# A change to a kernel

A Trainium2 kernel in raw Bass. Each change is traced through the code before it is run; then its result is given, and at the end why.

## The inputs

From the reference program:

~~~python
kernel_name = 'mk_gnn_ffn_d1_gnn_r8_33d9b1'
~~~

The reference program's inputs, by name, type and shape:

~~~text
x: float32 [6250, 512]
src: int32 [106250]
dst: int32 [106250]
L0_gnn_W_l: float32 [512, 512]
L0_gnn_b_l: float32 [512]
L0_gnn_W_r: float32 [512, 512]
L0_gnn_gamma: float32 [512]
L0_gnn_beta: float32 [512]
L0_ffn_Wg1: float32 [512, 16]
L0_ffn_bg1: float32 [16]
L0_ffn_Wg2: float32 [16, 8]
L0_ffn_bg2: float32 [8]
L0_ffn_W1: float32 [8, 512, 256]
L0_ffn_b1: float32 [8, 256]
L0_ffn_g1: float32 [8, 256]
L0_ffn_be1: float32 [8, 256]
L0_ffn_W2: float32 [8, 256, 256]
L0_ffn_b2: float32 [8, 256]
L0_ffn_g2: float32 [8, 256]
L0_ffn_be2: float32 [8, 256]
L0_ffn_W3: float32 [8, 256, 512]
L0_ffn_b3: float32 [8, 512]
~~~

## The kernel

This version passes the check below. Parts that the changes do not touch are left out, as marked.

~~~python
from contextlib import ExitStack
import concourse.bass as bass
from concourse import mybir
P = 128
N, D, H, E = 6250, 512, 256, 8
EDGES = 106250
G = 2 * E
TILES = -(-N // P)
LAST = N - (TILES - 1) * P
NPAD = TILES * P
KD, KH = D // P, H // P
ETILES = -(-EDGES // P)
# ... lines 13 to 19 left out
EPS = 1e-5
TABLE = 1024.0
# ... lines 22 to 24 left out
    def sb(name, shape, dt):
        return stage.enter_context(nc.sbuf_tensor(name, shape, dt))
    def pb(name, shape, dt):
        return stage.enter_context(nc.psum_tensor(name, shape, dt))
    def sem(name):
        return stage.enter_context(nc.semaphore(name))
    return sb, pb, sem
def wait_apart(eng, met, k, signal, value):
    if not isinstance(value, int):
        value = eng.snap(value)
    eng.wait_ge(met, k)
    eng.wait_ge(signal, value)
def build(nc, x, src_t, dst_t, dst_r, wl_t, wr_t, bl_b, gamma_t, beta_t, wall, wg1, bg1_b,
          bias_rows, row_mask, sel_in, wg2b, g1_t, be1_t, g2_t, be2_t, out):
    f32, f32r, f16, i32 = mybir.dt.float32, mybir.dt.float32r, mybir.dt.float16, mybir.dt.int32
    u32, bf16 = mybir.dt.uint32, mybir.dt.bfloat16
    ALU, ACT, AX = mybir.AluOpType, mybir.ActivationFunctionType, mybir.AxisListType
    with ExitStack() as whole:
# ... lines 43 to 48 stand in the diff
        s_const = sem("s_const")
        s_ident = sem("s_ident")
        bnmv = sb("bnmv", [P, KD, 2], f32)
        with ExitStack() as graph:
            sb, pb, sem = places(nc, graph)
            stats = sb("stats", [P, KD, TILES, 6], f32)
            one16 = sb("one16", [P, 2], f16)
            zero16 = sb("zero16", [P, D], f16)
# ... lines 57 to 64 left out
            with ExitStack() as stage:
                sb, pb, sem = places(nc, stage)
                NX = 4
                GROUPS = TILES // NX
# ... lines 69 to 71 left out
                mv = sb("mv", [P, 2 * NX, 2], f32)
                var_s = sb("var_s", [P, 2 * NX], f32)
                mhalf = sb("mhalf", [P, NX], f32)
# ... lines 75 to 79 left out
                s_lst, s_mv, s_var, s_r, s_xs, s_hi, s_lo = (
                    sem(f"s_t_{n}") for n in ("lst", "mv", "var", "r", "xs", "hi", "lo"))
# ... lines 82 to 115 left out
                def size(g):
                    return 1 if fixed(g) and g == GROUPS else NX
# ... lines 118 to 159 left out
                    def power(g, w):
                        n = size(g)
                        pool.wait_ge(s_var, g + 1)
                        nc.gpsimd.tensor_tensor(rstd[:, w * NX:w * NX + n], var_s[:, w * NX:w * NX + n],
                                                mhalf[:, 0:n], ALU.pow).then_inc(s_r, 1)
# ... lines 165 to 177 left out
                def _(dve):
# ... lines 179 to 196 left out
                    def step(g, w, i):
                        more = not fixed(g) or g < GROUPS
# ... lines 199 to 203 left out
                        for u in range(size(g)):
                            if not fixed(g) or g > 0:
                                dve.wait_ge(s_lo, g * NX + u - NX + 1)
                            nc.vector.tensor_scalar(xs[:, u, :], xin[:, w * NX + u, :],
                                                    mv[:, w * NX + u, 0:1], rstd[:, w * NX + u:w * NX + u + 1],
                                                    ALU.subtract, ALU.mult).then_inc(s_xs, 1)
# ... lines 210 to 218 left out
                    nc.vector.tensor_reduce(dmin[:, :], drf[:, :, :], AX.X, ALU.min).then_inc(s_bd, 1)
                    nc.vector.tensor_reduce(dmax[:, :], drf[:, :, :], AX.X, ALU.max).then_inc(s_bd, 1)
                    dve.wait_ge(s_bd, 4)
                    for c in range(ECHUNKS):
# ... lines 223 to 226 left out
                        nc.vector.scalar_tensor_tensor(out=rel[:, :], in0=topn[:, :],
                                                       scalar=dmin[:, c:c + 1], in1=rel0[:, :],
                                                       op0=ALU.is_ge, op1=ALU.mult).then_inc(s_bd, 1)
                        dve.wait_ge(s_bd, n + 2)
                        for j, score in enumerate((etp1, etneg)):
                            nc.vector.scalar_tensor_tensor(out=ends[:, j, :], in0=rel[:, :],
                                                           scalar=score[:, c:c + 1], in1=ends[:, j, :],
                                                           op0=ALU.mult, op1=ALU.max).then_inc(s_bd, 1)
# ... lines 235 to 259 left out
            with ExitStack() as stage:
                sb, pb, sem = places(nc, stage)
                idx = sb("idx", [P, 2 * AHEAD, SET], i32)
                rows = sb("rows", [P, 2 * AHEAD, SET, 2 * D], f16)
                hot = sb("hot", [P, 2 * AHEAD, SET, P], f16)
                cden = sb("cden", [P, 2], f32)
# ... lines 266 to 271 stand in the diff
                hs = sb("hs", [P, 2, D], f32)
                agg = [pb(f"agg{v}", [P, D], f32) for v in range(2)]
                cnt = [pb(f"cnt{v}", [P, D], f32) for v in range(2)]
                ps_m = pb("ps_m", [P, KD, P], f32)
                ps_x = pb("ps_x", [P, 2 * KD, P], f16)
# ... lines 277 to 280 left out
                s_got = [sem(f"s_got{q}") for q in range(2 * AHEAD)]
                s_used = sem("s_used")
# ... lines 283 to 290 stand in the diff
                    with eng.Fori(1, TILES // 2 - 1) as i:
                        body(i * 2 + 1, i, 1)
                        body(i * 2 + 2, i + 1, 0)
                    for t in range(TILES - 2, TILES + 2):
# ... lines 295 to 300 stand in the diff
                        self.groups = eng.alloc_register(name + "_groups")
                        self.last = [eng.alloc_register(f"{name}_last{q}") for q in range(2 * AHEAD)]
                        self.arrived = [eng.alloc_register(f"{name}_arrived{q}")
                                        for q in range(2 * AHEAD * arrivals)]
                        for r in (self.groups, *self.last):
# ... lines 306 to 308 left out
                    def over_groups(self, t, v, group):
                        eng = self.eng
                        first = eng.value_load(first_t[0:1, bass.ds(t, 1)], min_val=0, max_val=ETILES - 1)
# ... lines 312 to 322 left out
                        with eng.Fori(first, end, AHEAD * SET) as e:
# ... lines 324 to 326 left out
                def _(sp):
                    sets = Sets(sp, "sp")
                    def sources(e, end, q, free, g):
                        sp.wait_ge(s_used, free)
                        sp.dma_start(idx[:, q, :], src_t[:, bass.ds(e + LEAD, SET)]).then_inc(s_idx[q], 16)
                    def step(t, i, v):
# ... lines 333 to 340 stand in the diff
                    def gather(e, end, q, free, g):
                        def rows_of(k):
                            pool.indirect_dma_start(
                                rows[:, q, k, :], None, table,
                                bass.IndirectOffsetOnAxis(idx[:, q, k:k + 1], axis=0),
# ... lines 346 to 365 left out
                def _(dve):
                    sets = Sets(dve, "dve")
                    def hots(t, v):
                        def one_hot(e, end, q, free, g):
                            dve.wait_ge(s_used, free)
                            for k in range(SET):
                                last = nc.vector.tensor_scalar(hot[:, q, k, :], iota_j[:, :],
                                                               dstc[:, bass.ds(e + k, 1)],
                                                               negb[:, bass.ds(t, 1)],
                                                               ALU.subtract, ALU.is_equal)
                            last.then_inc(s_hot, 1)
                        sets.over_groups(t, v, one_hot)
                    hots(0, 0)
                    def step(t, i, v):
                        w = 1 - v
                        if there(t):
                            dve.wait_ge(s_agg, t + 1)
                            nc.vector.tensor_scalar(cden[:, v:v + 1], cnt[v][:, 0:1], 1.0, TABLE,
                                                    ALU.max, ALU.mult).then_inc(s_cden, 1)
                            dve.wait_ge(s_cden, t + 1)
# ... lines 386 to 391 stand in the diff
                                dve.wait_ge(s_hst[w], 16 * (i if v == 1 else i - 1))
                                dve.wait_ge(s_tht, t - 2)
# ... lines 394 to 399 stand in the diff
                                                    ).then_inc(s_mlo, 1)
                        if there(t - 2):
                            dve.wait_ge(s_tht, t - 1)
                            n = LAST if isinstance(t, int) and t == TILES + 1 else P
                            for b in range(KD):
                                nc.vector.bn_stats(stats[:, b, bass.ds(t - 2, 1), :], ps_ht[:, b, 0:n]
# ... lines 406 to 408 left out
                    for b in range(KD):
                        nc.vector.bn_aggr(bnmv[:, b, :], stats[:, b, :, :])
# ... lines 411 to 419 stand in the diff
                            act.wait_ge(s_rcnt, t + 1)
                            nc.scalar.activation(mean[:, v, :], agg[v][:, :], ACT.Copy,
                                                 scale=rcnt[:, v:v + 1]).then_inc(s_mean, 1)
                            act.wait_ge(s_trx, t + 1)
                            nc.scalar.activation(x_hl[:, :, :], ps_x[:, :, :], ACT.Copy, scale=1.0 / TABLE
# ... lines 425 to 427 left out
                        if there(t - 1):
# ... lines 429 to 434 stand in the diff
                    pe.sem_inc(s_used, 1)
                    sets = Sets(pe, "pe", True)
                    def gather(t, v):
                        def add(q, k):
# ... lines 439 to 473 left out
                    def linear(t):
# ... lines 475 to 482 left out
                        for b in range(KD):
                            for a, w in ((m_hi, w_hi), (m_hi, w_lo), (m_lo, w_hi)):
                                last = nc.tensor.matmul(ps_h[:, :], a[:, b, :], w[:, 0, b, :],
                                                        start=False, stop=(b == KD - 1 and a is m_lo))
                        last.then_inc(s_h, 1)
                    def turn(t, i, v):
                        pe.wait_ge(s_xt[v], 16 * (i + 1))
                        for b in range(2 * KD):
                            last = nc.tensor.transpose(ps_x[:, b, :], xt[:, v, b * P:(b + 1) * P],
                                                       ident16[:, :])
                        last.then_inc(s_trx, 1)
                        pe.wait_ge(s_mean, t + 1)
                        for b in range(KD):
                            last = nc.tensor.transpose(ps_m[:, b, :], mean[:, v, b * P:(b + 1) * P],
# ... lines 497 to 516 left out
        sb, pb, sem = places(nc, whole)
# ... lines 518 to 527 left out
        g1, be1, g2, be2 = (sb(n, [P, E * KH], f32) for n in ("g1", "be1", "g2", "be2"))
        with ExitStack() as stage:
# ... lines 530 to 583 left out
            def _(dve):
# ... lines 585 to 588 left out
                nc.vector.tensor_tensor(bsc[:, 0, :], small[:, 0:KD], gb[:, 0, :], ALU.mult).then_inc(s_k, 1)
                dve.wait_ge(s_k, 1)
                nc.vector.tensor_tensor(mh[:, :], bsc[:, 0, :], bnmv[:, :, 0], ALU.mult).then_inc(s_k, 1)
                dve.wait_ge(s_k, 2)
                nc.vector.tensor_tensor(bsc[:, 1, :], gb[:, 1, :], mh[:, :], ALU.subtract).then_inc(s_k, 1)
                dve.wait_ge(s_k, 3)
                for j in range(2):
                    for b in range(KD):
                        nc.vector.tensor_scalar(diag[:, j, b, :], ident[:, :], bsc[:, j, b:b + 1], None,
                                                ALU.mult).then_inc(s_diag, 1)
# ... lines 599 to 608 left out
                nc.vector.scalar_tensor_tensor(out=bias_hl[:, :], in0=bd[:, :], scalar=rmask[:, 1:2],
                                               in1=bh2[:, :], op0=ALU.mult, op1=ALU.add).then_inc(s_k, 1)
# ... lines 611 to 619 left out
            def _(pe):
                pe.wait_ge(s_diag, 2 * KD)
                for j in range(2):
                    for b in range(KD):
                        last = nc.tensor.matmul(ps_row[j][:, b * P:(b + 1) * P], ones32[:, :],
                                                diag[:, j, b, :], start=True, stop=True)
                    last.then_inc(s_row, 1)
        with ExitStack() as stage:
            sb, pb, sem = places(nc, stage)
            PAIRS = E // 2
# ... lines 630 to 636 stand in the diff
            z = [sb(f"z{y}", [P, W], f32) for y in range(2)]
            gel = [sb(f"gel{y}", [P, 4, P], f32) for y in range(2)]
            a_hi = [sb(f"a_hi{y}", [P, 4, P], f32r) for y in range(2)]
# ... lines 640 to 658 stand in the diff
            ps_2 = pb("ps_2", [P, W], f32)
            ps_t = [pb(f"ps_t{y}", [P, 4, P], f32) for y in range(2)]
# ... lines 661 to 676 stand in the diff
                body(0, 0, 0)
# ... lines 678 to 682 left out
            def lives(t, p, lag):
                return not isinstance(t, int) or 0 <= t * PAIRS + p - lag < TILES * PAIRS
            def before(t, first):
                return not (isinstance(t, int) and t < first)
            block = stage.enter_context(nc.Block())
            @block.sync
            def _(sp):
                def load(t, v, j):
# ... lines 691 to 702 stand in the diff
                load(0, 0, 0)
                load(1, 1, 0)
                def step(t, v, j):
                    if not isinstance(t, int) or t <= TILES - 3:
                        load(t + 2, v, j + 1)
                    if before(t, 1):
                        store(t - 1, 1 - v, j, LAST if isinstance(t, int) and t == TILES else P)
                units(sp, step)
                sp.wait_ge(s_out[0], 16 * (TILES // 2 + 1))
                sp.wait_ge(s_out[1], 16 * (TILES // 2))
            @block.gpsimd
            def _(pool):
                nc.gpsimd.memset(mhalf[:, :], -0.5)
                nc.gpsimd.memset(euler[:, :], 2.718281828459045)
                nc.gpsimd.memset(gbuf[:, :], 0.0).then_inc(s_c0, 1)
                pool.wait_ge(s_c0, 1)
                nc.gpsimd.memset(gbuf[:, G:G + 1], 1.0)
# ... lines 720 to 728 stand in the diff
                    n = t * PAIRS + (p - lag)
                    pool.wait_ge(s_ah[y], n + 1)
# ... lines 731 to 761 stand in the diff
                    src = ps_1[p % 2] if y == 0 else ps_2
                    dve.wait_ge(s_l[y], n + 1)
# ... lines 764 to 831 stand in the diff
                                            ALU.subtract, ALU.mult).then_inc(s_tn, 1)
                def low(t, v):
                    dve.wait_ge(s_thi, t + 1)
                    nc.vector.tensor_tensor(t_lo[:, v, :, :], ps_p[:, :, :], t_hi[:, v, :, :].bitcast(f32),
                                            ALU.subtract).then_inc(s_tlo, 1)
                def gate_bias(t):
# ... lines 838 to 892 stand in the diff
                def gelu(t, p, y, lag):
                    if not lives(t, p, lag):
                        return
                    n = t * PAIRS + (p - lag)
                    pair = (p - lag) % PAIRS
                    act.wait_ge(s_tr[y], n + 1)
                    if before(t, 2) or n >= 1:
                        act.wait_ge(s_al[y], n)
                    for c in range(4):
                        col = pair * 4 + c
                        last = nc.scalar.activation(gel[y][:, c, :], ps_t[y][:, c, :], ACT.Gelu,
                                                    scale=(g1, g2)[y][:, col:col + 1],
                                                    bias=(be1, be2)[y][:, col:col + 1])
                    last.then_inc(s_gl[y], 1)
                    act.wait_ge(s_gl[y], n + 1)
# ... lines 908 to 913 stand in the diff
                high(0, 0)
                def step(t, v, j):
                    more = not (isinstance(t, int) and t >= TILES - 1)
                    here = not (isinstance(t, int) and t == TILES)
                    for p in range(PAIRS):
# ... lines 919 to 924 stand in the diff
                            nc.scalar.activation(gbuf[:, 0:G], gpre[:, :], ACT.Gelu).then_inc(s_gel, 1)
                        if p == 1 and here:
                            act.wait_ge(s_gtr, t + 1)
                            nc.scalar.activation(gt[:, :], ps_p[:, 0, :], ACT.Copy).then_inc(s_gt, 1)
                units(act, step)
            @block.tensor
            def _(pe):
                pe.wait_ge(s_c0, 2)
                def three(out, pairs, start, stop):
                    passes = [(a, w) for ah, al, wh, wl in pairs for a, w in ((ah, wh), (ah, wl), (al, wh))]
                    for k, (a, w) in enumerate(passes):
                        last = nc.tensor.matmul(out, a, w, start=start and k == 0,
                                                stop=stop and k == len(passes) - 1)
                    return last
                def bias(out, row, cols):
                    nc.tensor.matmul(out, sel[:, row:row + 1].to_broadcast([32, P]), bias_hl[:, cols],
                                     start=True, stop=False)
# ... lines 942 to 948 stand in the diff
                def layer1(t, p, v):
                    if not lives(t, p, 0):
                        return
                    n = t * PAIRS + p
                    if p == 0:
                        pe.wait_ge(s_tlo, t + 1)
                    if before(t, 1) or n >= 2:
                        pe.wait_ge(s_z[0], n - 1)
                    o = ps_1[p % 2][:, :]
                    bias(o, p, slice(0, D))
                    three(o, [(t_hi[:, v, b, :], t_lo[:, v, b, :],
                               w_hi[:, (p * KD + b) * W:(p * KD + b + 1) * W],
                               w_lo[:, (p * KD + b) * W:(p * KD + b + 1) * W]) for b in range(KD)],
                          False, True).then_inc(s_l[0], 1)
                def turn(t, p, y, lag):
# ... lines 964 to 966 left out
                    pe.wait_ge(s_z[y], n + 1)
                    if before(t, 2) or n >= 1:
                        pe.wait_ge(s_gl[y], n)
                    for c in range(4):
                        last = nc.tensor.transpose(ps_t[y][:, c, :], z[y][:, c * P:(c + 1) * P], ident[:, :])
                    last.then_inc(s_tr[y], 1)
                def layer2(t, p):
# ... lines 974 to 978 left out
                    if before(t, 2) or n >= 1:
                        pe.wait_ge(s_z[1], n)
                    nc.tensor.matmul(ps_2[:, :], sel[:, 4 + pair:5 + pair].to_broadcast([32, P]),
                                     bias_hl[:, :], start=True, stop=False)
                    for e in range(2):
                        at = [W2_AT + ((2 * pair + e) * KH + b) * H for b in range(KH)]
                        last = three(ps_2[:, e * H:(e + 1) * H],
# ... lines 986 to 988 left out
                    last.then_inc(s_l[1], 1)
                def layer3(t, p):
# ... lines 991 to 994 left out
                    if before(t, 2) or n >= 1:
                        pe.wait_ge(s_cmb, n * 2)
                    for e in range(2):
                        at = [W3_AT + ((2 * p + e) * KH + b) * D for b in range(KH)]
                        bias(ps_3[e][:, :], 8 + 2 * p + e, slice(0, D))
                        last = three(ps_3[e][:, :],
# ... lines 1001 to 1003 left out
                    last.then_inc(s_l[2], 1)
                transpose(0, 0)
                def step(t, v, j):
                    more = not (isinstance(t, int) and t >= TILES - 1)
                    here = not (isinstance(t, int) and t == TILES)
# ... lines 1009 to 1083 left out
~~~

## The check

Each version is built for the chip and then run in the instruction-level simulator with its race detector on. The run must end, and the outputs must be finite and agree with the reference within bounds. A version can fail by a data race, a semaphore race, a deadlock, NaN or inf, wrong values, a read of memory that it has not written, or a refusal by the build. The simulator fills memory that was never written with NaN and refuses most reads of bytes that still belong to an earlier tile.

## Change 1, to the kernel above

~~~diff
--- before.py
+++ after.py
@@ -43,6 +43,7 @@
         sb, pb, sem = places(nc, whole)
         table = nc.dram_tensor("table", (NPAD, 2 * D), f16).ap()
         h_rows = nc.dram_tensor("h_rows", (NPAD, D), f32).ap()
+        u_rows = nc.dram_tensor("u_rows", (NPAD, D), f32).ap()
         ident = sb("ident", [P, P], f32)
         ident16 = sb("ident16", [P, P], f16)
         ones32 = sb("ones32", [P, P], f32)
@@ -266,6 +267,7 @@
                 rcnt = sb("rcnt", [P, 2], f32)
                 mean = sb("mean", [P, 2, D], f32)
                 xt = sb("xt", [P, 2, 2 * D], f16)
+                xu = sb("xu", [P, 2, D], f32)
                 m_hi = sb("m_hi", [P, KD, P], f32r)
                 m_lo = sb("m_lo", [P, KD, P], f32r)
                 x_hl = sb("x_hl", [P, 2 * KD, P], f32r)
@@ -283,8 +285,11 @@
                 (s_agg, s_cden, s_rcnt, s_mean, s_trm, s_trx, s_mhi, s_mlo, s_xhl, s_h, s_hs, s_tht,
                  s_bs) = (sem(f"s_a_{n}") for n in ("agg", "cden", "rcnt", "mean", "trm", "trx", "mhi",
                                                     "mlo", "xhl", "h", "hs", "tht", "bs"))
+                s_u1, s_u2 = sem("s_u1"), sem("s_u2")
                 s_xt = [sem(f"s_xt{v}") for v in range(2)]
+                s_xu = [sem(f"s_xu{v}") for v in range(2)]
                 s_hst = [sem(f"s_hst{v}") for v in range(2)]
+                s_ust = [sem(f"s_ust{v}") for v in range(2)]
                 def over_tiles(eng, body):
                     for t in range(3):
                         body(t, t // 2, t % 2)
@@ -295,6 +300,8 @@
                         body(t, t // 2, t % 2)
                 def there(t):
                     return not isinstance(t, int) or 0 <= t < TILES
+                def size(t):
+                    return LAST if isinstance(t, int) and t == TILES - 1 else P
                 class Sets:
                     def __init__(self, eng, name, arrivals=False):
                         self.eng = eng
@@ -333,8 +340,9 @@
                         if there(t):
                             sets.over_groups(t, v, sources)
                     over_tiles(sp, step)
-                    sp.wait_ge(s_hst[0], 16 * (TILES // 2 + 1))
-                    sp.wait_ge(s_hst[1], 16 * (TILES // 2))
+                    for stored in (s_hst, s_ust):
+                        sp.wait_ge(stored[0], 16 * (TILES // 2 + 1))
+                        sp.wait_ge(stored[1], 16 * (TILES // 2))
                 @block.gpsimd
                 def _(pool):
                     sets = Sets(pool, "pool", True)
@@ -386,6 +394,13 @@
                             nc.vector.reciprocal(rcnt[:, v:v + 1], cden[:, v:v + 1]).then_inc(s_rcnt, 1)
                         if there(t + 1):
                             hots(t + 1, w)
+                        if there(t):
+                            n = size(t)
+                            dve.wait_ge(s_xt[v], 16 * (i + 1))
+                            dve.wait_ge(s_xu[v], 16 * (i + 1))
+                            nc.vector.scalar_tensor_tensor(out=xu[0:n, v, :], in0=xt[0:n, v, 0:D],
+                                                           scalar=1.0 / TABLE, in1=xu[0:n, v, :],
+                                                           op0=ALU.mult, op1=ALU.add).then_inc(s_u1, 1)
                         if there(t - 1):
                             dve.wait_ge(s_h, t)
                             if not (isinstance(t, int) and t < 3):
@@ -394,6 +409,10 @@
                             nc.vector.tensor_tensor(hs[:, w, :], ps_h[:, :], bl[:, :], ALU.add
                                                     ).then_inc(s_hs, 1)
                         if there(t):
+                            dve.wait_ge(s_u1, t + 1)
+                            nc.vector.scalar_tensor_tensor(out=xu[0:n, v, :], in0=xt[0:n, v, D:],
+                                                           scalar=1.0 / TABLE, in1=xu[0:n, v, :],
+                                                           op0=ALU.mult, op1=ALU.add).then_inc(s_u2, 1)
                             dve.wait_ge(s_mhi, t + 1)
                             nc.vector.tensor_tensor(m_lo[:, :, :], ps_m[:, :, :],
                                                     m_hi[:, :, :].bitcast(f32), ALU.subtract
@@ -411,9 +430,13 @@
                 @block.scalar
                 def _(act):
                     def fetch(t, i, v):
+                        n = size(t)
                         if not (isinstance(t, int) and t < 2):
                             act.wait_ge(s_trx, t - 1)
+                            act.wait_ge(s_u2, t - 1)
+                            act.wait_ge(s_ust[v], 16 * i)
                         act.dma_start(xt[:, v, :], table[bass.ds(t * P, P), :]).then_inc(s_xt[v], 16)
+                        act.dma_start(xu[0:n, v, :], x[bass.ds(t * P, n), :]).then_inc(s_xu[v], 16)
                     def step(t, i, v):
                         if there(t):
                             fetch(t, i, v)
@@ -429,6 +452,11 @@
                             act.wait_ge(s_hs, t)
                             act.dma_start(h_rows[bass.ds((t - 1) * P, P), :], hs[:, 1 - v, :]
                                           ).then_inc(s_hst[1 - v], 16)
+                        if there(t):
+                            n = size(t)
+                            act.wait_ge(s_u2, t + 1)
+                            act.dma_start(u_rows[bass.ds(t * P, n), :], xu[0:n, v, :]
+                                          ).then_inc(s_ust[v], 16)
                     over_tiles(act, step)
                 @block.tensor
                 def _(pe):
@@ -630,7 +658,6 @@
             W = 2 * H
             xa = sb("xa", [P, 2, D], f32)
             ht = sb("ht", [P, D], f32)
-            pr = sb("pr", [P, 2 * D], f16)
             acc = sb("acc", [P, 2, D], f32)
             t_hi = sb("t_hi", [P, 2, KD, P], f32r)
             t_lo = sb("t_lo", [P, 2, KD, P], f32r)
@@ -640,19 +667,20 @@
             a_lo = [sb(f"a_lo{y}", [P, 4, P], f32r) for y in range(2)]
             st = [sb(f"st{y}", [P, 2, 6], f32) for y in range(3)]
             mv = [sb(f"mvy{y}", [P, 2, 2], f32) for y in range(3)]
+            rs = [sb(f"rs{y}", [P, 2], f32) for y in range(3)]
             ve = [sb(f"ve{y}", [P, 2], f32) for y in range(3)]
-            rs = [sb(f"rs{y}", [P, 2], f32) for y in range(3)]
             mhalf = sb("mhalf2", [P, 2], f32)
-            euler = sb("euler", [P, E], f32)
+            shift = sb("shift", [P, 2], f32)
+            euler = sb("euler", [P, 2], f32)
             iota8 = sb("iota8", [P, E], f32)
             gpre = sb("gpre", [P, G], f32)
             gbuf = sb("gbuf", [P, P], f32)
             gt = sb("gt", [P, P], f32)
-            top = sb("top", [P, 2, 8], f32)
+            top = sb("top", [P, 8], f32)
             topi = sb("topi", [P, 8], u32)
             topf = sb("topf", [P, 8], f32)
-            lm, ex, gates, ca, cb = (sb(n, [P, E], f32) for n in ("lm", "ex", "gates", "ca", "cb"))
-            sums = sb("sums", [P, 4], f32)
+            lm, ex, sums = (sb(n, [P, 2], f32) for n in ("lm", "ex", "sums"))
+            ca, cb = (sb(n, [P, E], f32) for n in ("ca", "cb"))
             wtop = sb("wtop", [P, 2], f32)
             cw = sb("cw", [P, 2, E], f32)
             ps_1 = [pb(f"ps_1{v}", [P, W], f32) for v in range(2)]
@@ -661,16 +689,18 @@
             ps_3 = [pb(f"ps_3{e}", [P, D], f32) for e in range(2)]
             ps_p = pb("ps_p", [P, 4, P], f32)
             s_c0, s_load, s_loadx = sem("s_c0"), sem("s_load"), [sem("s_lx0"), sem("s_lx1")]
-            s_bn1, s_bn2, s_u1, s_u2, s_x1, s_pst, s_pmv, s_pve, s_ppow, s_tn, s_ttr, s_thi, s_tlo = (
-                sem(f"s_p_{n}") for n in ("bn1", "bn2", "u1", "u2", "x1", "st", "mv", "ve", "pow",
-                                          "tn", "ttr", "thi", "tlo"))
-            s_g1, s_gpre, s_gel, s_gtr, s_gt, s_g2, s_lm, s_ex, s_cw = (
-                sem(f"s_g_{n}") for n in ("g1", "gpre", "gel", "gtr", "gt", "g2", "lm", "ex", "cw"))
-            s_sm = [sem(f"s_sm{k}") for k in range(10)]
+            s_bn1, s_bn2, s_x1, s_pst, s_pmv, s_pve, s_ppow, s_tn, s_ttr, s_thi, s_tlo = (
+                sem(f"s_p_{n}") for n in ("bn1", "bn2", "x1", "st", "mv", "ve", "pow", "tn", "ttr", "thi",
+                                          "tlo"))
+            (s_g1, s_gpre, s_gel, s_gtr, s_gt, s_g2, s_top, s_lm, s_topi, s_topf, s_ex, s_sum, s_rec,
+             s_wtop, s_cab, s_cw) = (
+                sem(f"s_g_{n}") for n in ("g1", "gpre", "gel", "gtr", "gt", "g2", "top", "lm", "topi",
+                                          "topf", "ex", "sum", "rec", "wtop", "cab", "cw"))
             s_l = [sem(f"s_l{y}") for y in range(3)]
             s_st, s_mv, s_ve, s_pow, s_z, s_tr, s_gl, s_ah, s_al = (
                 [sem(f"s_{n}{y}") for y in range(2)]
                 for n in ("st", "mv", "ve", "pow", "z", "tr", "gl", "ah", "al"))
+            s_shift = sem("s_shift")
             s_cmb = sem("s_cmb")
             s_out = [sem("s_out0"), sem("s_out1")]
             def units(eng, body):
@@ -691,12 +721,10 @@
                     n = LAST if isinstance(t, int) and t == TILES - 1 else P
                     if before(t, 1):
                         sp.wait_ge(s_ttr, t)
-                        sp.wait_ge(s_u2, t)
                     sp.dma_start(ht[:, :], h_rows[bass.ds(t * P, P), :]).then_inc(s_load, 16)
-                    sp.dma_start(pr[:, :], table[bass.ds(t * P, P), :]).then_inc(s_load, 16)
                     if before(t, 2):
                         sp.wait_ge(s_cmb, t * E - 15)
-                    sp.dma_start(xa[0:n, v, :], x[bass.ds(t * P, n), :]).then_inc(s_loadx[v], 16)
+                    sp.dma_start(xa[0:n, v, :], u_rows[bass.ds(t * P, n), :]).then_inc(s_loadx[v], 16)
                 def store(t, v, j, n=P):
                     sp.wait_ge(s_cmb, t * E + E)
                     sp.dma_start(out[bass.ds(t * P, n), :], acc[0:n, v, :]).then_inc(s_out[v], 16)
@@ -720,9 +748,21 @@
                 nc.gpsimd.iota(iota8[:, :], pattern=[[1, E]], base=0, channel_multiplier=0,
                                allow_small_or_imprecise_dtypes=True).then_inc(s_c0, 1)
                 pool.wait_ge(s_c0, 2)
-                def power(y, n, k=2):
-                    nc.gpsimd.tensor_tensor(rs[y][:, 0:k], ve[y][:, 0:k], mhalf[:, 0:k], ALU.pow
-                                            ).then_inc(s_pow[y] if y < 2 else s_ppow, 1)
+                def scales(t, y, p, lag):
+                    if not lives(t, p, lag):
+                        return
+                    n = t * PAIRS + (p - lag)
+                    wait_apart(pool, s_c0, 2, s_mv[y], n + 1)
+                    nc.gpsimd.tensor_scalar(ve[y][:, :], mv[y][:, :, 1], EPS, None, ALU.add
+                                            ).then_inc(s_ve[y], 1)
+                    pool.wait_ge(s_ve[y], n + 1)
+                    nc.gpsimd.tensor_tensor(rs[y][:, :], ve[y][:, :], mhalf[:, :], ALU.pow
+                                            ).then_inc(s_pow[y], 1)
+                    if y == 0:
+                        wait_apart(pool, s_c0, 2, s_pow[0], n + 1)
+                        nc.gpsimd.scalar_tensor_tensor(out=shift[:, :], in0=mv[0][:, :, 0], scalar=-1.0,
+                                                       in1=rs[0][:, :], op0=ALU.mult, op1=ALU.mult
+                                                       ).then_inc(s_shift, 1)
                 def split(t, p, y, lag):
                     if not lives(t, p, lag):
                         return
@@ -731,31 +771,31 @@
                     nc.gpsimd.tensor_tensor(a_lo[y][:, :, :], gel[y][:, :, :],
                                             a_hi[y][:, :, :].bitcast(f32), ALU.subtract
                                             ).then_inc(s_al[y], 1)
-                def normal(t, y, p, lag):
-                    if lives(t, p, lag):
-                        pool.wait_ge(s_ve[y], t * PAIRS + (p - lag) + 1)
-                        power(y, 0)
                 def prepare(t):
+                    wait_apart(pool, s_c0, 2, s_pmv, t + 1)
+                    nc.gpsimd.tensor_scalar(ve[2][:, 0:1], mv[2][:, 0, 1:2], EPS, None, ALU.add
+                                            ).then_inc(s_pve, 1)
                     pool.wait_ge(s_pve, t + 1)
-                    power(2, t, 1)
+                    nc.gpsimd.tensor_tensor(rs[2][:, 0:1], ve[2][:, 0:1], mhalf[:, 0:1], ALU.pow
+                                            ).then_inc(s_ppow, 1)
                 prepare(0)
                 def step(t, v, j):
                     for p in range(PAIRS):
-                        if p == 2 and not (isinstance(t, int) and t >= TILES - 1):
-                            prepare(t + 1)
-                        normal(t, 0, p, 0)
-                        split(t, p, 0, 1)
-                        normal(t, 1, p, 2)
+                        scales(t, 0, p, 0)
+                        scales(t, 1, p, 2)
                         if p == 3 and not (isinstance(t, int) and t == TILES):
                             pool.wait_ge(s_lm, t + 1)
                             nc.gpsimd.tensor_tensor(ex[:, :], euler[:, :], lm[:, :], ALU.pow
                                                     ).then_inc(s_ex, 1)
+                        if p == 2 and not (isinstance(t, int) and t >= TILES - 1):
+                            prepare(t + 1)
+                        split(t, p, 0, 1)
                         split(t, p, 1, 3)
                 units(pool, step)
             @block.vector
             def _(dve):
                 dve.wait_ge(s_c0, 2)
-                def moments(t, p, y, lag):
+                def sums_of(t, p, y, lag):
                     if not lives(t, p, lag):
                         return
                     n = t * PAIRS + (p - lag)
@@ -764,68 +804,64 @@
                     for e in range(2):
                         last = nc.vector.bn_stats(st[y][:, e, :], src[:, e * H:(e + 1) * H])
                     last.then_inc(s_st[y], 1)
+                def moments(t, p, y, lag):
+                    if not lives(t, p, lag):
+                        return
+                    n = t * PAIRS + (p - lag)
+                    if y == 0 and (before(t, 1) or n >= 1):
+                        dve.wait_ge(s_shift, n)
                     wait_apart(dve, s_c0, 2, s_st[y], n + 1)
                     for e in range(2):
                         last = nc.vector.bn_aggr(mv[y][:, e, :], st[y][:, e, :])
                     last.then_inc(s_mv[y], 1)
-                    dve.wait_ge(s_mv[y], n + 1)
-                    nc.vector.tensor_scalar(ve[y][:, :], mv[y][:, :, 1], EPS, None, ALU.add
-                                            ).then_inc(s_ve[y], 1)
-                def normal(t, p, y, lag):
-                    if not lives(t, p, lag):
+                def normal(t, p):
+                    if not lives(t, p, 2):
                         return
-                    n = t * PAIRS + (p - lag)
-                    src = ps_1[p % 2] if y == 0 else ps_2
-                    dve.wait_ge(s_pow[y], n + 1)
+                    n = t * PAIRS + (p - 2)
+                    dve.wait_ge(s_pow[1], n + 1)
                     if before(t, 2) or n >= 1:
-                        dve.wait_ge(s_tr[y], n)
+                        dve.wait_ge(s_tr[1], n)
                     for e in range(2):
-                        last = nc.vector.tensor_scalar(z[y][:, e * H:(e + 1) * H],
-                                                       src[:, e * H:(e + 1) * H],
-                                                       mv[y][:, e, 0:1], rs[y][:, e:e + 1],
+                        last = nc.vector.tensor_scalar(z[1][:, e * H:(e + 1) * H],
+                                                       ps_2[:, e * H:(e + 1) * H],
+                                                       mv[1][:, e, 0:1], rs[1][:, e:e + 1],
                                                        ALU.subtract, ALU.mult)
-                    last.then_inc(s_z[y], 1)
-                def combine(t, v, j, p):
+                    last.then_inc(s_z[1], 1)
+                def combine(t, v, j, p, e):
                     if not lives(t, p, 4):
                         return
                     n = t * E + (2 * p - E)
-                    dve.wait_ge(s_l[2], t * PAIRS + (p - 4) + 1)
-                    dve.wait_ge(s_cw, t)
-                    if p == 0 and before(t, 3):
-                        dve.wait_ge(s_out[1 - v], 16 * (j - 1 if v == 0 else j))
-                    for e in range(2):
-                        first = p == 0 and e == 0
-                        if not first:
-                            dve.wait_ge(s_cmb, n + e)
-                        nc.vector.scalar_tensor_tensor(
-                            out=acc[:, 1 - v, :], in0=ps_3[e][:, :], scalar=cw[:, 1 - v, 2 * p + e:2 * p + e + 1],
-                            in1=(xa if first else acc)[:, 1 - v, :], op0=ALU.mult, op1=ALU.add
-                        ).then_inc(s_cmb, 1)
-                def batch_norm(t, v, j):
-                    dve.wait_ge(s_load, t * 32 + 32)
-                    dve.wait_ge(s_loadx[v], 16 * (j + 1))
+                    first = p == 0 and e == 0
+                    if e == 0:
+                        dve.wait_ge(s_l[2], t * PAIRS + (p - 4) + 1)
+                    if first:
+                        dve.wait_ge(s_cw, t)
+                        if before(t, 3):
+                            dve.wait_ge(s_out[1 - v], 16 * (j - 1 if v == 0 else j))
+                    else:
+                        dve.wait_ge(s_cmb, n + e)
+                    nc.vector.scalar_tensor_tensor(
+                        out=acc[:, 1 - v, :], in0=ps_3[e][:, :], scalar=cw[:, 1 - v, 2 * p + e:2 * p + e + 1],
+                        in1=(xa if first else acc)[:, 1 - v, :], op0=ALU.mult, op1=ALU.add
+                    ).then_inc(s_cmb, 1)
+                def batch_norm_scale(t):
+                    dve.wait_ge(s_load, t * 16 + 16)
                     nc.vector.tensor_tensor(ht[:, :], ht[:, :], scale_r[:, :], ALU.mult).then_inc(s_bn1, 1)
-                    nc.vector.scalar_tensor_tensor(out=xa[:, v, :], in0=pr[:, 0:D], scalar=1.0 / TABLE,
-                                                   in1=xa[:, v, :], op0=ALU.mult, op1=ALU.add
-                                                   ).then_inc(s_u1, 1)
+                def batch_norm_shift(t):
                     dve.wait_ge(s_bn1, t + 1)
                     nc.vector.tensor_tensor(ht[:, :], ht[:, :], shift_r[:, :], ALU.add).then_inc(s_bn2, 1)
-                    dve.wait_ge(s_u1, t + 1)
-                    nc.vector.scalar_tensor_tensor(out=xa[:, v, :], in0=pr[:, D:], scalar=1.0 / TABLE,
-                                                   in1=xa[:, v, :], op0=ALU.mult, op1=ALU.add
-                                                   ).then_inc(s_u2, 1)
+                def graph_part(t, v, j):
+                    dve.wait_ge(s_loadx[v], 16 * (j + 1))
                     dve.wait_ge(s_bn2, t + 1)
-                    dve.wait_ge(s_u2, t + 1)
                     nc.vector.scalar_tensor_tensor(out=xa[:, v, :], in0=ht[:, :], scalar=0.0,
                                                    in1=xa[:, v, :], op0=ALU.max, op1=ALU.add
                                                    ).then_inc(s_x1, 1)
+                def row_sums(t, v):
                     dve.wait_ge(s_x1, t + 1)
                     nc.vector.bn_stats(st[2][:, 0, :], xa[:, v, :]).then_inc(s_pst, 1)
+                def row_moments(t):
                     wait_apart(dve, s_c0, 2, s_pst, t + 1)
                     nc.vector.bn_aggr(mv[2][:, 0, :], st[2][:, 0, :]).then_inc(s_pmv, 1)
-                    dve.wait_ge(s_pmv, t + 1)
-                    nc.vector.tensor_scalar(ve[2][:, 0:1], mv[2][:, 0, 1:2], EPS, None, ALU.add
-                                            ).then_inc(s_pve, 1)
                 def layer_norm(t, v):
                     dve.wait_ge(s_ppow, t + 1)
                     nc.vector.tensor_scalar(ht[:, :], xa[:, v, :], mv[2][:, 0, 0:1], rs[2][:, 0:1],
@@ -838,55 +874,87 @@
                     dve.wait_ge(s_g1, t + 1)
                     nc.vector.tensor_tensor(gpre[:, :], ps_p[:, 0, 0:G], bg1[:, :], ALU.add
                                             ).then_inc(s_gpre, 1)
-                def logits(t):
+                def largest(t):
                     wait_apart(dve, s_c0, 2, s_g2, t + 1)
-                    nc.vector.max(top[:, 0, :], ps_p[:, 0, 0:E]).then_inc(s_sm[0], 1)
-                    dve.wait_ge(s_sm[0], t + 1)
-                    nc.vector.tensor_scalar(lm[:, :], ps_p[:, 0, 0:E], top[:, 0, 0:1], None, ALU.subtract
+                    nc.vector.max(top[:, :], ps_p[:, 0, 0:E]).then_inc(s_top, 1)
+                def minus_largest(t):
+                    wait_apart(dve, s_c0, 2, s_top, t + 1)
+                    nc.vector.max_index(topi[:, :], top[:, :], ps_p[:, 0, 0:E]).then_inc(s_topi, 1)
+                    nc.vector.tensor_scalar(lm[:, :], top[:, 0:2], top[:, 0:1], None, ALU.subtract
                                             ).then_inc(s_lm, 1)
+                def numbers(t):
+                    dve.wait_ge(s_topi, t + 1)
+                    nc.vector.tensor_copy(topf[:, 0:2], topi[:, 0:2]).then_inc(s_topf, 1)
+                def total(t):
+                    dve.wait_ge(s_ex, t + 1)
+                    nc.vector.tensor_tensor(sums[:, 0:1], ex[:, 0:1], ex[:, 1:2], ALU.add).then_inc(s_sum, 1)
+                def inverse(t):
+                    dve.wait_ge(s_sum, t + 1)
+                    nc.vector.reciprocal(sums[:, 1:2], sums[:, 0:1]).then_inc(s_rec, 1)
+                def shares(t):
+                    dve.wait_ge(s_rec, t + 1)
+                    nc.vector.tensor_scalar(wtop[:, :], ex[:, :], sums[:, 1:2], None, ALU.mult
+                                            ).then_inc(s_wtop, 1)
+                def by_expert(t):
+                    dve.wait_ge(s_topf, t + 1)
+                    dve.wait_ge(s_wtop, t + 1)
+                    for k, c in enumerate((ca, cb)):
+                        last = nc.vector.tensor_scalar(c[:, :], iota8[:, :], topf[:, k:k + 1],
+                                                       wtop[:, k:k + 1], ALU.is_equal, ALU.mult)
+                    last.then_inc(s_cab, 1)
                 def weights(t, v):
-                    def link(k, ins):
-                        ins.then_inc(s_sm[k], 1)
-                        wait_apart(dve, s_c0, 2, s_sm[k], t + 1)
-                    dve.wait_ge(s_ex, t + 1)
-                    link(1, nc.vector.reduce_sum(sums[:, 0:1], ex[:, :], axis=AX.X))
-                    link(2, nc.vector.reciprocal(sums[:, 1:2], sums[:, 0:1]))
-                    link(3, nc.vector.tensor_scalar(gates[:, :], ex[:, :], sums[:, 1:2], None, ALU.mult))
-                    link(4, nc.vector.max(top[:, 1, :], gates[:, :]))
-                    link(5, nc.vector.max_index(topi[:, :], top[:, 1, :], gates[:, :]))
-                    nc.vector.tensor_copy(topf[:, 0:2], topi[:, 0:2])
-                    link(6, nc.vector.tensor_tensor(sums[:, 2:3], top[:, 1, 0:1], top[:, 1, 1:2], ALU.add))
-                    link(7, nc.vector.reciprocal(sums[:, 3:4], sums[:, 2:3]))
-                    link(8, nc.vector.tensor_scalar(wtop[:, :], top[:, 1, 0:2], sums[:, 3:4], None, ALU.mult))
-                    nc.vector.tensor_scalar(ca[:, :], iota8[:, :], topf[:, 0:1], wtop[:, 0:1],
-                                            ALU.is_equal, ALU.mult)
-                    link(9, nc.vector.tensor_scalar(cb[:, :], iota8[:, :], topf[:, 1:2], wtop[:, 1:2],
-                                                    ALU.is_equal, ALU.mult))
+                    dve.wait_ge(s_cab, t + 1)
                     nc.vector.tensor_tensor(cw[:, v, :], ca[:, :], cb[:, :], ALU.add).then_inc(s_cw, 1)
-                batch_norm(0, 0, 0)
+                batch_norm_scale(0)
+                batch_norm_shift(0)
+                graph_part(0, 0, 0)
+                row_sums(0, 0)
+                row_moments(0)
                 layer_norm(0, 0)
                 low(0, 0)
                 def step(t, v, j):
                     more = not (isinstance(t, int) and t >= TILES - 1)
                     here = not (isinstance(t, int) and t == TILES)
                     for p in range(PAIRS):
+                        sums_of(t, p, 0, 0)
+                        if p == 3 and here:
+                            numbers(t)
                         moments(t, p, 0, 0)
+                        if p == 3 and more:
+                            low(t + 1, 1 - v)
+                        sums_of(t, p, 1, 2)
+                        if p == 3 and here:
+                            total(t)
+                        if p == 2 and more:
+                            row_moments(t + 1)
+                        moments(t, p, 1, 2)
+                        if p == 0 and here:
+                            gate_bias(t)
+                        if p == 0 and more:
+                            batch_norm_scale(t + 1)
+                        if p == 3 and here:
+                            inverse(t)
+                        normal(t, p)
+                        if p == 0 and more:
+                            batch_norm_shift(t + 1)
                         if p == 1 and more:
-                            batch_norm(t + 1, 1 - v, j if v == 0 else j + 1)
+                            graph_part(t + 1, 1 - v, j if v == 0 else j + 1)
+                        if p == 2 and here:
+                            largest(t)
                         if p == 2 and more:
                             layer_norm(t + 1, 1 - v)
-                        if p == 0 and here:
-                            gate_bias(t)
-                        normal(t, p, 0, 0)
-                        moments(t, p, 1, 2)
-                        combine(t, v, j, p)
-                        if p == 3 and more:
-                            low(t + 1, 1 - v)
+                        if p == 3 and here:
+                            shares(t)
+                        combine(t, v, j, p, 0)
+                        if p == 1 and more:
+                            row_sums(t + 1, 1 - v)
                         if p == 2 and here:
-                            logits(t)
+                            minus_largest(t)
+                        if p == 3 and here:
+                            by_expert(t)
+                        combine(t, v, j, p, 1)
                         if p == 3 and here:
                             weights(t, v)
-                        normal(t, p, 1, 2)
                 units(dve, step)
             @block.scalar
             def _(act):
@@ -908,6 +976,18 @@
                     if before(t, 2) or n >= 1:
                         act.wait_ge(s_l[y + 1], n)
                     nc.scalar.activation(a_hi[y][:, :, :], gel[y][:, :, :], ACT.Copy).then_inc(s_ah[y], 1)
+                def normal(t, p):
+                    if not lives(t, p, 0):
+                        return
+                    n = t * PAIRS + p
+                    act.wait_ge(s_shift, n + 1)
+                    if before(t, 1) or n >= 1:
+                        act.wait_ge(s_tr[0], n)
+                    for e in range(2):
+                        last = nc.scalar.activation(z[0][:, e * H:(e + 1) * H],
+                                                    ps_1[p % 2][:, e * H:(e + 1) * H], ACT.Identity,
+                                                    scale=rs[0][:, e:e + 1], bias=shift[:, e:e + 1])
+                    last.then_inc(s_z[0], 1)
                 def high(t, v):
                     act.wait_ge(s_ttr, t + 1)
                     nc.scalar.activation(t_hi[:, v, :, :], ps_p[:, :, :], ACT.Copy).then_inc(s_thi, 1)
@@ -919,6 +999,7 @@
                         if p == 3 and more:
                             high(t + 1, 1 - v)
                         gelu(t, p, 0, 1)
+                        normal(t, p)
                         gelu(t, p, 1, 3)
                         if p == 0 and here:
                             act.wait_ge(s_gpre, t + 1)
@@ -942,7 +1023,7 @@
                 def transpose(t, v):
                     pe.wait_ge(s_tn, t + 1)
                     if before(t, 1):
-                        pe.wait_ge(s_lm, t)
+                        pe.wait_ge(s_topi, t)
                     for b in range(KD):
                         last = nc.tensor.transpose(ps_p[:, b, :], ht[:, b * P:(b + 1) * P], ident[:, :])
                     last.then_inc(s_ttr, 1)
~~~

### Trace

1. Hunks in order.
- DRAM `u_rows` is added, plus `xu` (2·512·4 = 4096 bytes per partition) and the semaphores `s_u1`, `s_u2`, `s_xu[v]`, `s_ust[v]`, and a graph-stage `size(t)`.
- SP's end wait covers both stores. DVE gains two adds into `xu`. Activation gains a fetch of `x` and a store to `u_rows`.
- Last stage: `pr` goes; `euler`, `lm`, `ex`, `sums` shrink to [P, 2]; `shift` and `s_shift` appear; `s_sm` becomes named semaphores.
- SP loads `xa` from `u_rows`, and `s_load` rises 16 per tile.
- Pool: `scales` does epsilon, power and, for y = 0, shift. The pool step is reordered.
- DVE: `sums_of`/`moments` are split, `normal` serves y = 1 only, and the gate chain is cut up and interleaved.
- Activation writes `z[0]` by `normal`. PE's `transpose` waits `s_topi`.

2. Does the graph stage order `xu`?
- TILES = 49, LAST = 106. Tile 0: fetch without waits; DVE waits `s_xt[0]` 16 and `s_xu[0]` 16, adds, `s_u1` = 1, then waits `s_u1` 1, adds, `s_u2` = 1. Activation waits `s_u2` 1 and stores.
- Tile 2 (i = 1, v = 0): fetch waits `s_trx` 1, `s_u2` 1, `s_ust[0]` 16, so both DVE reads of `xt` and the store are over.
- A middle tile, t = 2·10+1 = 21, i = 10, v = 1: it waits `s_ust[1]` 160, the ten stores of tiles 1 to 19.
- Tile 48 is a Python int, so n = 106, and DVE's `n` is set before the `there(t - 2)` block reuses the name.
- The stores number 25 and 24, matching SP's end waits. The skill's DMA page wants a full count before reuse, and each slot has its own semaphore with one DMA in flight.

3. Can Activation's wait on `s_u2` close a cycle? DVE's second add follows `hs`, which needs `s_h`, and precedes the wait on `s_mhi`. Activation waits `s_hs` for the same `hs` just before. Nothing DVE waits for before the add is shown to come after that store, so no cycle appears in the printed lines. The AHEAD and SET values are left out, so no SBUF total can be formed.

4. Are the last stage's loads right? `u_rows` rows 0 to 6249 are written, and the same row counts are read. `s_load` waits `t * 16 + 16`, one DMA per tile. Overwriting `xa[v]` for t waits `s_cmb` 8t−15, the first combine of tile t−2, which is its last reader. Dropping the `s_u2` wait goes with dropping `pr`.

5. Gate values: `lm` = top[0:2] − top[0], `ex` = e^lm, divided by the sum of two. This equals the renormalised top-two softmax. `max_index` reads `ps_p` and increments `s_topi`; PE waits for that before overwriting `ps_p`. `lm` now reads SBUF only. Shapes [P, 2] agree for `euler`, `lm` and `ex`.

6. Does anything hold `rs[0]` and `shift` for Activation?
- Pool at n waits `s_mv[0]` n+1. DVE's `moments` waits `s_shift` n and `s_st` n+1, and `layer1` waits `s_z[0]` n−1.
- Activation's `normal` for n−1, which reads `rs[0]` and `shift`, ends with `s_z[0]` = n. None of these printed waits covers it.
- Only PE's order of `turn` (waiting `s_z[0]` for n−1) against `layer1` for n could cover it, and those step lines are left out. The race stays possible, not certain.

7. `mv[0]` is held by `s_shift` n. For y = 1, the readers of `mv[1]` and `rs[1]` at n−1 are Pool's ops, finished before `s_pow[1]`, and DVE's own `normal`. DVE's next `moments` first waits `s_st[1]` n+1, raised by DVE's own `bn_stats` issued after that `normal`, and Pool's next write of `rs[1]` waits `s_mv[1]` n+1, so both are ordered.

8. Does the reordered gate chain agree between Pool and DVE? Take t = 0, p = 3.
- Pool's step: `scales(t, 0, p, 0)`, then `scales(t, 1, p, 2)`, then `pool.wait_ge(s_lm, t + 1)` and the `ex` power with `.then_inc(s_ex, 1)`.
- In `scales(0, 1, 3, 2)`, y = 1 and n = 0·4 + 1 = 1. `lives` holds because 1 lies in 0 to 195. It waits `s_mv[1]` ≥ 2.
- DVE's step at p = 3: `sums_of(t, p, 0, 0)`, `numbers(0)`, `moments(t, p, 0, 0)`, `low(1, 1)`, `sums_of(t, p, 1, 2)`, then `total(0)`, and only afterwards `moments(t, p, 1, 2)`.
- `total(0)` waits `dve.wait_ge(s_ex, t + 1)`, that is `s_ex` ≥ 1.

9. Could `s_mv[1]` already be 2? `moments` with y = 1 and lag 2 is dead at p = 0 and 1 (n = −2, −1). It gives 1 at p = 2 (n = 0), and the second increment is exactly the call at p = 3 after `total`. Only `last.then_inc(s_mv[y], 1)` raises it, once per live call.

10. Could `s_ex` be 1 earlier? Its one increment is the p = 3 power, which follows `scales(t, 1, p, 2)` in Pool's program. A wait blocks the issuing queue. So Pool holds at `s_mv[1]` ≥ 2 while DVE holds at `s_ex` ≥ 1, and each increment lies behind the other's wait. This happens on every schedule in tile 0.

11. Do earlier waits reach that place? At p = 2 DVE does `largest(0)` and `minus_largest(0)`, giving `s_lm` 1 and `s_topi` 1. Pool's p = 2 has scales, `prepare(1)` and split, matched by `row_moments(1)` before `layer_norm(1)`. `scales(0, 1, 2, 2)` waits `s_mv[1]` 1, supplied before DVE's `normal`. No earlier cycle appears in the printed lines, though PE's step is left out.

12. Is the Identity activation legal? It reads PSUM `ps_1` and writes SBUF `z[0]`, with [P, 1] scale and bias, giving rs·x − mean·rs. ScalarE may read PSUM. Pool's operands (`mv`, `rs`, `ve`, `shift`) are all in SBUF.

13. Weighing: the `rs[0]`/`shift` reuse of step 6 is a possible race resting on unseen PE order. The crossing of steps 8 to 10 rests wholly on printed lines, involves only Pool and DVE, and is certain in the first tile. The forecast is a hang with DVE at `total(0)` and Pool in `scales` for y = 1, n = 1.

Verdict before the run: it deadlocks (chance of passing: 3 in 100).

### Result

The version was refused by the build.

~~~text
ValueError: I-9274: Engine Pool is invalid for TensorScalarPtr instruction. Must be DVE. A scalar_tensor_tensor runs only on the Vector engine (DVE), and the compiler refuses the program. Use nc.vector.scalar_tensor_tensor
  line 794, in _: units(pool, step)
  line 707, in units: body(0, 0, 0)
  line 784, in step: scales(t, 0, p, 0)
  line 763, in scales: nc.gpsimd.scalar_tensor_tensor(out=shift[:, :], in0=mv[0][:, :, 0], scalar=-1.0,
~~~

## Trying a fix

The message says that Pool cannot run the `scalar_tensor_tensor` writing `shift`, reached in `scales(t, 0, p, 0)`. The change moved that product to Pool. A repair must form -mean·rs there: a `tensor_tensor` product, then a `tensor_scalar` by -1.0, with a semaphore between. This keeps it off the DVE. The other printed `scalar_tensor_tensor` calls are on `nc.vector`. The refusal hides the crossing that trace steps 8 to 10 establish: Pool waits `s_mv[1]` 2 before the `ex` power, while DVE waits `s_ex` 1 before that `moments`. The power must precede `scales(t, 1, p, 2)`. Step 6's reuse is also open at n = 1 to 3, where `split(t, p, 1, 3)` in the step before is dead, so Pool must wait `s_z[0]` n.

~~~diff
--- before.py
+++ after.py
@@ -702,4 +702,5 @@
                 for n in ("st", "mv", "ve", "pow", "z", "tr", "gl", "ah", "al"))
             s_shift = sem("s_shift")
+            s_neg = sem("s_neg")
             s_cmb = sem("s_cmb")
             s_out = [sem("s_out0"), sem("s_out1")]
@@ -753,4 +754,6 @@
                         return
                     n = t * PAIRS + (p - lag)
+                    if y == 0 and (before(t, 1) or n >= 1):
+                        pool.wait_ge(s_z[0], n)
                     wait_apart(pool, s_c0, 2, s_mv[y], n + 1)
                     nc.gpsimd.tensor_scalar(ve[y][:, :], mv[y][:, :, 1], EPS, None, ALU.add
@@ -761,7 +764,9 @@
                     if y == 0:
                         wait_apart(pool, s_c0, 2, s_pow[0], n + 1)
-                        nc.gpsimd.scalar_tensor_tensor(out=shift[:, :], in0=mv[0][:, :, 0], scalar=-1.0,
-                                                       in1=rs[0][:, :], op0=ALU.mult, op1=ALU.mult
-                                                       ).then_inc(s_shift, 1)
+                        nc.gpsimd.tensor_tensor(shift[:, :], mv[0][:, :, 0], rs[0][:, :], ALU.mult
+                                                ).then_inc(s_neg, 1)
+                        wait_apart(pool, s_c0, 2, s_neg, n + 1)
+                        nc.gpsimd.tensor_scalar(shift[:, :], shift[:, :], -1.0, None, ALU.mult
+                                                ).then_inc(s_shift, 1)
                 def split(t, p, y, lag):
                     if not lives(t, p, lag):
@@ -783,9 +788,9 @@
                     for p in range(PAIRS):
                         scales(t, 0, p, 0)
-                        scales(t, 1, p, 2)
                         if p == 3 and not (isinstance(t, int) and t == TILES):
                             pool.wait_ge(s_lm, t + 1)
                             nc.gpsimd.tensor_tensor(ex[:, :], euler[:, :], lm[:, :], ALU.pow
                                                     ).then_inc(s_ex, 1)
+                        scales(t, 1, p, 2)
                         if p == 2 and not (isinstance(t, int) and t >= TILES - 1):
                             prepare(t + 1)
~~~

Pool now issues only `tensor_tensor` and `tensor_scalar`, and `s_shift` still rises once per unit, after the negation. `s_ex` no longer lies behind `s_mv[1]`, so `total` is released. The wait on `s_z[0]` n needs only the preceding `normal`, whose `s_shift` is already supplied. Risks are one more semaphore, the left-out PE order, and the graph stage's unknown space total with `xu`. A pass is somewhat more likely than not. Chance of passing: 66 in 100.

The patched version passed the check.

The refusal is gone and the patched version passes, though it was not run on a chip. The patch cures the refusal and uncrosses the waits, giving up one fused instruction. Corrections: the product was not "moved", since the old `normal` subtracted; Pool also issues `memset` and `iota`. The repair need not form the product on Pool: the message names `nc.vector.scalar_tensor_tensor`. "The power must precede" is too strong: `total` could follow `moments`. "Pool must wait `s_z[0]` n" is too strong as well: the guard rests on left-out PE order, which may already cover n = 1 to 3, and its effect alone was not tested. The wait also needs more than `s_shift`: Activation's `normal` for n−1 waits `s_tr[0]` n−1 and follows the work issued before it on Activation.

## Why change 1 failed

The rule that decides the refusal comes from the message: a `scalar_tensor_tensor` runs only on the Vector engine. Before the change, DVE's `normal` subtracted the mean and multiplied by `rs[0]` in one `tensor_scalar`, so no `shift` was needed.

The second fault has its own rule: two in-order queues deadlock when each waits for an increment that lies behind the other's wait. Before the change, the only semaphore from Pool, apart from the start-up `s_c0`, that DVE itself waited for in its step at p = 3 before `moments` for y = 1 was `s_pow[0]`, from work earlier in Pool's step; `s_ex` was first waited in `weights`, after it.

On a chip. The build refuses this version, so no program exists and nothing reaches a chip.

The trace in hindsight. Step 12 went wrong. It closed the Pool operands with "are all in SBUF" and did not ask whether Pool may run the instruction. Memory was checked, the engine was not. The printed kernel gave the warning: each `scalar_tensor_tensor` printed there is on `nc.vector`. Step 13 then ranked only run-time faults, though a build refusal comes before all of them.

Steps 8 to 10 hold on the printed lines. That cycle was not run, because the build stopped first; the patched version lacks it, since the `ex` power now stands between the two `scales` calls.

Step 6's possible race on `rs[0]` and `shift` was not run either. The patched version waits for `s_z[0]` before writing them, so its pass does not show whether the race was there. Step 6 also left out one printed cover: from n = 4 on, `split(t, p, 1, 3)` of the step before waits for `s_ah[1]`, which Activation raises after its `normal` for n−1.

To carry over. When a change writes a compute instruction for an engine on which the printed kernel does not use it, check first that the engine accepts that instruction, and only then its operands and semaphores. A refusal at build time comes before any deadlock or race, and can hide one.
